# A change to a kernel

A Trainium2 kernel in Tile. Each change is traced through the code before it is run; then its result is given, and at the end why.

## The inputs

From the reference program:

~~~python
kernel_name = 'mk_adj_resnorm_d2_adj_512_afa544'
def setup_inputs(seed: int = 0):
    np.random.seed(seed)
    _w = jnp.asarray
    def _rec_inputs():
        import jax
        import jax.numpy as jnp
        _gk = jax.random.key(seed)
        x = -0.0002928 + 1 * jax.random.normal(jax.random.fold_in(_gk, 1), (64, 256, 512), jnp.float32)
        _a = jax.random.bernoulli(jax.random.fold_in(_gk, 2), 0.125, (256, 256))
        _af = _a.astype(jnp.float32)
        adj = _af
        return x, adj
    x, adj = _rec_inputs()
    def _L0_gnn_setup():
        import jax, jax.numpy as jnp
        import numpy as np
        B, N, D, H = (4, 2048, 512, 8)
        HD = D // H
        key = jax.random.key(seed)
        ks = jax.random.split(key, 10)
        x = jax.random.normal(ks[0], (B, N, D), dtype=jnp.float32)
        adj = (jax.random.uniform(ks[1], (N, N)) < 0.1).astype(jnp.float32)
        s = 1.0 / np.sqrt(D)
        Wq = jax.random.normal(ks[2], (D, D), dtype=jnp.float32) * s
        Wk = jax.random.normal(ks[3], (D, D), dtype=jnp.float32) * s
        Wv = jax.random.normal(ks[4], (D, D), dtype=jnp.float32) * s
        Wo = jax.random.normal(ks[5], (D, D), dtype=jnp.float32) * s
        bq = jnp.zeros((D,), jnp.float32)
        bk = jnp.zeros((D,), jnp.float32)
        bv = jnp.zeros((D,), jnp.float32)
        bo = jnp.zeros((D,), jnp.float32)
        return {'x': x, 'adj': adj, 'Wq': Wq, 'bq': bq, 'Wk': Wk, 'bk': bk, 'Wv': Wv, 'bv': bv, 'Wo': Wo, 'bo': bo}
    _L0_gnn_all = _L0_gnn_setup()
    _L0_gnn_in = {k: v for k, v in _L0_gnn_all.items() if k in ('Wq', 'bq', 'Wk', 'bk', 'Wv', 'bv', 'Wo', 'bo', )}
    del _L0_gnn_all
    def _L1_gnn_setup():
        import jax, jax.numpy as jnp
        import numpy as np
        B, N, D, O = (8, 4096, 512, 512)
        key = jax.random.key(seed)
        k1, k2, k3, k4 = jax.random.split(key, 4)
        x = jax.random.normal(k1, (B, N, D), dtype=jnp.float32)
        adj = jax.random.uniform(k2, (N, N), dtype=jnp.float32)
        weight = jax.random.normal(k3, (D, O), dtype=jnp.float32) * 0.02
        bias = jax.random.normal(k4, (O,), dtype=jnp.float32) * 0.02
        return {'x': x, 'adj': adj, 'weight': weight, 'bias': bias}
    _L1_gnn_all = _L1_gnn_setup()
    _L1_gnn_in = {k: v for k, v in _L1_gnn_all.items() if k in ('weight', 'bias', )}
    del _L1_gnn_all
    return {
        "x": x,
        "adj": adj,
        "L0_gnn_Wq": _L0_gnn_in["Wq"],
        "L0_gnn_bq": _L0_gnn_in["bq"],
        "L0_gnn_Wk": _L0_gnn_in["Wk"],
        "L0_gnn_bk": _L0_gnn_in["bk"],
        "L0_gnn_Wv": _L0_gnn_in["Wv"],
        "L0_gnn_bv": _L0_gnn_in["bv"],
        "L0_gnn_Wo": _L0_gnn_in["Wo"],
        "L0_gnn_bo": _L0_gnn_in["bo"],
        "L1_gnn_weight": _L1_gnn_in["weight"],
        "L1_gnn_bias": _L1_gnn_in["bias"],
    }
~~~

## The kernel

This version passes the check below. Parts that the changes do not touch are left out, as marked.

~~~python
import math
from contextlib import ExitStack
import concourse.bass as bass
import concourse.tile as tile
from concourse import mybir
from concourse.masks import make_identity
F32 = mybir.dt.float32
F32R = mybir.dt.float32r
I32 = mybir.dt.int32
AF = mybir.ActivationFunctionType
OP = mybir.AluOpType
AX = mybir.AxisListType
P = 128
H = 8
EPS = 1e-5
FINE = 4096.0
MASKED = -1000000000.0
RANGE = 1e15
def tile_adj_resnorm(tc, x, adj, wq, bq, wk, bk, wv, bv, wo, bo, w1, b1, out):
    good = fast(tc, x, adj, wq, bq, wk, bk, wv, bv, wo, bo, w1, b1, out)
    with tc.If(good < P):
        general(tc, x, adj, wq, bq, wk, bk, wv, bv, wo, bo, w1, b1, out)
def fast(tc, x, adj, wq, bq, wk, bk, wv, bv, wo, bo, w1, b1, out):
    nc = tc.nc
    B, N, D = x.shape
    HD = D // H
    DC = D // P
    NC = N // P
    NP = B // 2
    HF = D // 2
    assert B % 2 == 0 and B > 2 and D == 512 and N == 256 and HD == 64
    qscale = 1.0 / math.sqrt(HD)
    xc = x.rearrange("(t b) (c p) d -> t b c p d", b=2, p=P)
    xb = x.rearrange("(t b) (m i) (d q j) -> t d q i (b m) j", b=2, i=32, d=DC, q=4)
    xr = x.rearrange("(t b) (c p) d -> t p b c d", b=2, p=P)
    outr = out.rearrange("(t b) (c p) d -> t b p c d", b=2, p=P)
    ctx = ExitStack()
    pool = lambda name, bufs, **kw: ctx.enter_context(tc.tile_pool(name=name, bufs=bufs, **kw))
    cpool = pool("consts", 1)
# ... lines 40 to 46 stand in the diff
    qk = pool("qk", 3)
    four = pool("four", 4)
# ... lines 49 to 55 stand in the diff
            for q in range(4):
# ... lines 57 to 64 stand in the diff
        t = XC[0, i] = four.tile([P, D], F32, name="v")
# ... lines 66 to 89 stand in the diff
        return t
    def on_all(b, name):
# ... lines 92 to 117 stand in the diff
        for i, part in enumerate((high, low, diff)):
            nc.sync.dma_start(SCRATCH[name, i][:, k], part.bitcast(F32))
    LOADS = [(1 + n // 4, n % 4) for n in range(4 * NP - 4)]
    def load_next():
        if LOADS:
            load_x(*LOADS.pop(0))
    def cut_low(a, cut, low):
        nc.vector.tensor_scalar(cut.bitcast(I32), a.bitcast(I32), -int(FINE), None, op0=OP.bitwise_and)
# ... lines 126 to 137 stand in the diff
        load_next()
    bv_s = cpool.tile([P, DC], F32, name="bv")
    for d in range(DC):
        nc.sync.dma_start(bv_s[:, d:d + 1], bv.rearrange("(g h a i u) -> g a h i u", h=4, a=2, i=32, u=1)[d // 2, d % 2])
    bo_s, b1_s = on_all(bo, "bo"), on_all(b1, "b1")
    power = cpool.tile([P, 4], F32, name="power")
    nc.gpsimd.memset(power, -0.5)
    adjT = cpool.tile([P, NC, N], F32R, name="adjT")
    mask = adjT.bitcast(F32)
    acc = cpool.tile([P, N // 32], F32, name="acc")
    def adj_t():
        pt = ps_mm.tile([P, NC, N], F32, name="mm")
        for mc in range(NC):
            for c in range(NC):
                nc.tensor.transpose(pt[:, mc, c * P:(c + 1) * P], adj_s[:, c, mc * P:(mc + 1) * P], ident)
        nc.vector.tensor_copy(adjT, pt)
        square = one.tile([P, NC, N], F32, name="vc")
        nc.vector.tensor_tensor(square, adj_s, adj_s, op=OP.mult)
        nc.vector.tensor_tensor(square, square, adj_s, op=OP.not_equal)
        nc.vector.memset(acc, 0.0)
        nc.vector.tensor_reduce(acc[:, 0:1], square, AX.XY, OP.max)
        nc.vector.tensor_scalar(acc, acc, RANGE * RANGE, None, op0=OP.mult)
# ... lines 160 to 180 stand in the diff
        ready = [d for d in due if d[0] <= 0]
# ... lines 182 to 215 stand in the diff
            pt = ps_mm.tile([P, DC, P], F32, name="mm")
            if i == 0:
                for d in range(DC):
                    if d % 2 == 0:
                        t = qk.tile([P, 2, D], F32, name="kT")
                    XF[p, d] = t[:, d % 2]
            for d in range(DC):
                nc.tensor.transpose(pt[:, d, :], xs[:, d * P:(d + 1) * P], ident)
            for d in range(DC):
                to = XF[p, d][:, i * P:(i + 1) * P]
                if d % 2:
                    nc.scalar.activation(to, pt[:, d], AF.Copy)
                else:
                    nc.vector.tensor_copy(to, pt[:, d])
        else:
            if p > 1:
                XF[p, i] = xpool.tile([P, D], F32, name="xT")
                XC[p, i] = xs
            elif i % 2 == 0:
                t = four.tile([P, 2, D], F32, name="o")
                XF[p, i], XF[p, i + 1] = t[:, 0], t[:, 1]
            nc.vector.transpose(XF[p, i], xs)
            if p == 1:
                load_next()
# ... lines 240 to 295 stand in the diff
        for kc in range(NC):
            sc = [ps_at.tile([P, 2, N], F32, name="at") for s in range(2)]
            for a in range(2):
                for s in range(2):
                    r = slice(s * HD, (s + 1) * HD)
                    nc.tensor.matmul(sc[s][:, a, :], K[p, g][r, a, b, kc * P:(kc + 1) * P], Q[p, g][r, a, b, :],
                                     start=True, stop=True)
            e = E[p, u, kc] = one.tile([P, 2, 2, N], F32, name=f"e{kc}")
            for s in range(2):
                nc.scalar.activation(e[:, s], sc[s], AF.Exp, scale=qscale)
            later(1 + kc, masked, p, u, kc)
    def masked(p, u, kc):
        e = E[p, u, kc].rearrange("p s a n -> p (s a) n")
        nc.vector.tensor_tensor(e, e, mask[:, kc:kc + 1, :].to_broadcast([P, 4, N]), op=OP.mult)
        if kc:
            later(1, summed, p, u)
    def summed(p, u):
        sm = SM[p, u] = one.tile([P, 2, 2, N], F32, name="sm")
# ... lines 314 to 321 stand in the diff
        sm = SM.pop((p, u))
        at = ps_at.tile([P, 2, N], F32, name="at")
        for h in range(4):
            nc.tensor.matmul(at[h * 32:(h + 1) * 32, 0, :], ones, sm[:, h % 2, h // 2, :], start=True, stop=True)
        zc = one.tile([P, N], F32, name="zc")
        nc.scalar.activation(zc, at[:, 0, :], AF.Copy)
        at = ps_at.tile([P, 2, N], F32, name="at")
        for a in range(2):
            for kc in range(NC):
                for h in range(4):
                    col = g * HF + h * HD + a * 32
                    nc.tensor.matmul(at[h * 32:(h + 1) * 32, a, :], V[p, b][:, kc, col:col + 32],
                                     e[kc][:, h % 2, h // 2, :], start=kc == 0, stop=kc == NC - 1)
        vc = one.tile([P, 2, N], F32, name="vc")
        nc.scalar.activation(vc, at, AF.Copy)
        divided(p, u, vc, zc)
    def divided(p, u, vc, zc):
        g, b = UNITS[u]
        z = one.tile([P, N], F32, name="z")
        nc.vector.transpose(z, zc)
        z1 = z.rearrange("p (j k) -> p j k", k=32)[:, :, 0]
        rz = small.tile([P, N // 32], F32, name="rz")
# ... lines 344 to 431 stand in the diff
        pm = ps_mm.tile([P, 2, N], F32, name="mm")
        for j in range(2):
            for mc in range(NC):
# ... lines 435 to 568 stand in the diff
    with tc.manual_schedule(engines={mybir.EngineType.PE}):
        window(0)
# ... lines 571 to 576 stand in the diff
    least = one.tile([P, 1], F32, name="least")
    nc.vector.tensor_reduce(least, good, AX.X, OP.min)
    count = ps_mm.tile([P, 1], F32, name="mm")
    nc.tensor.matmul(count[0:32], ones, least, start=True, stop=True)
    n_good = one.tile([1, 1], mybir.dt.int32, name="n_good")
    nc.vector.tensor_copy(n_good, count[0:1])
    got = nc.values_load(n_good[0:1, 0:1], min_val=0, max_val=P,
# ... lines 584 to 586 left out
def general(tc, x, adj, wq, bq, wk, bk, wv, bv, wo, bo, w1, b1, out):
    nc = tc.nc
    B, N, D = x.shape
    DC, NC, G, HG = D // P, N // P, 2, H // 2
    xr = x.rearrange("b (c p) d -> b p c d", p=P)
    outr = out.rearrange("b (c p) d -> b p c d", p=P)
    with ExitStack() as ctx:
        cpool = ctx.enter_context(tc.tile_pool(name="g_consts", bufs=1))
        work = ctx.enter_context(tc.tile_pool(name="g_work", bufs=1))
        small = ctx.enter_context(tc.tile_pool(name="g_small", bufs=2))
        ps_sc = ctx.enter_context(tc.tile_pool(name="g_sc", bufs=1, space=bass.MemoryType.PSUM))
        ps_mm = ctx.enter_context(tc.tile_pool(name="g_mm", bufs=2, space=bass.MemoryType.PSUM))
        ident = cpool.tile([P, P], F32, name="g_ident")
        make_identity(nc, ident)
        def weights(w, name):
            t = cpool.tile([P, DC, D], F32, name=name)
            nc.sync.dma_start(t, w.rearrange("(c p) e -> p c e", p=P))
            return t
        def on_all(b, name):
            t = cpool.tile([P, D], F32, name=name)
            nc.sync.dma_start(t, b.partition_broadcast(P))
            return t
        def by_partition(b, name):
            t = cpool.tile([P, DC], F32, name=name)
            nc.sync.dma_start(t, b.rearrange("(c p) -> p c", p=P))
            return t
        wq_s, wk_s, wv_s = weights(wq, "g_wq"), weights(wk, "g_wk"), weights(wv, "g_wv")
        wo_s, w1_s = weights(wo, "g_wo"), weights(w1, "g_w1")
        bq_s, bk_s = by_partition(bq, "g_bq"), by_partition(bk, "g_bk")
        bv_s, bo_s, b1_s = on_all(bv, "g_bv"), on_all(bo, "g_bo"), on_all(b1, "g_b1")
        adj_s = cpool.tile([P, NC, N], F32, name="g_adj")
        nc.sync.dma_start(adj_s, adj.rearrange("(c p) m -> p c m", p=P))
        mask = cpool.tile([P, NC, N], F32, name="g_mask")
        nc.vector.tensor_scalar(mask, adj_s, -1.0, 1.0, op0=OP.mult, op1=OP.add)
        nc.vector.tensor_scalar(mask, mask, MASKED, None, op0=OP.mult)
        adjT = cpool.tile([P, NC, N], F32, name="g_adjT")
        pt = ps_mm.tile([P, NC, N], F32, name="g_mm")
# ... lines 624 to 627 left out
        power = cpool.tile([P, 1], F32, name="g_power")
        nc.gpsimd.memset(power, -0.5)
        def flipped(to, rows, c):
            pt = ps_mm.tile([P, DC, P], F32, name="g_mm")
            for d in range(DC):
                nc.tensor.transpose(pt[:, d, :], rows[:, c, d * P:(d + 1) * P], ident)
            nc.vector.tensor_copy(to[:, :, c * P:(c + 1) * P], pt)
        def product(left, right, n):
            pm = ps_mm.tile([P, n], F32, name="g_mm")
            for d in range(DC):
                nc.tensor.matmul(pm, left(d), right(d), start=d == 0, stop=d == DC - 1)
            return pm
        def layer_norm(y, res, pm):
            nc.vector.tensor_tensor(y, pm, res, op=OP.add)
            st = small.tile([P, nc.vector.BN_STATS_DIM], F32, name="g_st")
            nc.vector.bn_stats(st, y)
            mv = small.tile([P, nc.vector.BN_AGGR_DIM], F32, name="g_mv")
            nc.vector.bn_aggr(mv, st)
            ve = small.tile([P, 1], F32, name="g_ve")
            nc.vector.tensor_scalar(ve, mv[:, 1:2], EPS, None, op0=OP.add)
            rstd = small.tile([P, 1], F32, name="g_rstd")
            nc.gpsimd.tensor_tensor(rstd, ve, power, op=OP.pow)
            nc.vector.tensor_scalar(y, y, mv[:, 0:1], rstd, op0=OP.subtract, op1=OP.mult)
        with tc.For_i(0, B, 1) as i:
            X = work.tile([P, NC, D], F32, name="g_x")
            nc.sync.dma_start(X, xr[bass.ds(i, 1)].rearrange("o p c d -> p (o c) d"))
            XT = work.tile([P, DC, N], F32, name="g_xT")
            for c in range(NC):
                flipped(XT, X, c)
            QT = work.tile([P, DC, N], F32, name="g_qT")
            KT = work.tile([P, DC, N], F32, name="g_kT")
            for w, b, to in ((wq_s, bq_s, QT), (wk_s, bk_s, KT)):
                for c in range(DC):
                    pm = product(lambda d: w[:, d, c * P:(c + 1) * P], lambda d: XT[:, d, :], N)
                    nc.vector.tensor_scalar(to[:, c, :], pm, b[:, c:c + 1], None, op0=OP.add)
            nc.vector.tensor_scalar(QT, QT, 1.0 / math.sqrt(D // H), None, op0=OP.mult)
            V = work.tile([P, NC, D], F32, name="g_v")
            for c in range(NC):
                pm = product(lambda d: XT[:, d, c * P:(c + 1) * P], lambda d: wv_s[:, d, :], D)
                nc.vector.tensor_tensor(V[:, c, :], pm, bv_s, op=OP.add)
                nc.vector.tensor_tensor(X[:, c, :], X[:, c, :], bo_s, op=OP.add)
            O = work.tile([P, NC, D], F32, name="g_o")
            for c in range(NC):
                for g in range(G):
                    sc = ps_sc.tile([P, 2, HG // 2, N], F32, name="g_sc")
# ... lines 673 to 677 left out
                    e = work.tile([P, HG, N], F32, name="g_e")
                    nc.vector.tensor_tensor(e, sc.rearrange("p s a n -> p (s a) n"),
                                            mask[:, c:c + 1, :].to_broadcast([P, HG, N]), op=OP.add)
                    top = small.tile([P, HG], F32, name="g_top")
# ... lines 682 to 723 left out
def kernel(**inputs):
# ... lines 725 to 730 left out
    arrays, args = {}, []
    for name in _INS:
        a = _np.ascontiguousarray(inputs[name])
        arrays[f"in_{name}_dram"] = a
        args.append(nc.dram_tensor(f"in_{name}_dram", a.shape, _mybir.dt.from_np(a.dtype), kind="ExternalInput").ap())
    for i, (shape, dtype) in enumerate(_OUTS):
        dt = _mybir.dt.from_np(_np.dtype(dtype))
        args.append(nc.dram_tensor(f"out_{i}_dram", shape, dt, kind="ExternalOutput").ap())
# ... lines 739 to 743 left out
~~~

## The check

Each version is built for the chip and then run in the instruction-level simulator with its race detector on. The run must end, and the outputs must be finite and agree with the reference within bounds. A version can fail by a data race, a semaphore race, a deadlock, NaN or inf, wrong values, a read of memory that it has not written, or a refusal by the build. The simulator fills memory that was never written with NaN and refuses most reads of bytes that still belong to an earlier tile. Tile gives a tile its slot at its first write; tiles of one tag take their slots in the order in which the code first writes them, while other ready work may be reordered; a deadlock over slots is found when the kernel is built.

## Change 1, to the kernel above

~~~diff
--- before.py
+++ after.py
@@ -40,7 +40,9 @@
     xpool = pool("xp", 1)
     stage = pool("stage", 4)
     parts = pool("parts", 4)
-    wring = pool("wr", 5)
+    chunks = pool("chunks", 3)
+    differences = pool("differences", 4)
+    wring = pool("wr", 6)
     scratch = pool("scratch", 1, space=bass.MemoryType.DRAM)
     rpool = pool("rp", 2)
     one = pool("one", 1)
@@ -49,7 +51,7 @@
     small = pool("small", 2)
     ps_at = pool("ps_at", 4, space=bass.MemoryType.PSUM)
     ps_mm = pool("ps_mm", 4, space=bass.MemoryType.PSUM)
-    XC, R, XF, XG, XL, XD, Q, K, V, E, SM, O, HL, Y, ST = ({} for _ in range(15))
+    XC, R, XF, XG, XL, XD, Q, K, V, E, SM, O, HL, Y, ST, CP = ({} for _ in range(16))
     def load_x(p, i):
         if p < NP:
             t = XC[p, i] = stage.tile([P, D], F32, name="x")
@@ -57,8 +59,9 @@
                 nc.sync.dma_start(t[q * 32:(q + 1) * 32].rearrange("i (m j) -> i m j", j=32), xb[p, i, q])
     def load_r(p):
         if p < NP:
-            R[p] = rpool.tile([P, 2, NC, D], F32, name="r")
-            nc.sync.dma_start(R[p], xr[p])
+            t = rpool.tile([P, 2, NC, D], F32, name="r")
+            nc.sync.dma_start(t, xr[p])
+            R[p] = [t[:, b] for b in range(2)]
     ones = cpool.tile([P, 32], F32, name="ones")
     nc.gpsimd.memset(ones, 1.0)
     for i in range(4):
@@ -66,24 +69,6 @@
         nc.sync.dma_start(t, xc[0, i // 2, i % 2])
     ident = one.tile([P, P], F32, name="zc")
     make_identity(nc, ident)
-    W, B12 = {}, {}
-    def weights(name, w, b12, queue, by_head=False):
-        t = W[name] = cpool.tile([P, 7, 2, HF], F32, name="w" + name)
-        b12 = B12[name] = one.tile([P, 2, 2, HF], F32, name=b12)[:, 0]
-        for to, k, n in ((t[:, 0], 0, 0), (t[:, 1], 1, 0), (b12, 0, 1), (t[:, 2], 1, 1)):
-            quarter = w[k * HF:(k + 1) * HF, n * HF:(n + 1) * HF]
-            if by_head:
-                for a in range(2):
-                    queue.dma_start(to[:, a], quarter.rearrange("(h a i) e -> a h i e", h=4, a=2)[a])
-            else:
-                queue.dma_start(to, quarter.rearrange("(c p) e -> p c e", p=P))
-    def weight_sums(name):
-        t, b12 = W[name], B12[name]
-        b11, b21, b22, t1, t2, t3, t4 = (t[:, i] for i in range(7))
-        nc.vector.tensor_tensor(t1, b12, b11, op=OP.subtract)
-        nc.vector.tensor_tensor(t2, b22, t1, op=OP.subtract)
-        nc.vector.tensor_tensor(t3, b22, b12, op=OP.subtract)
-        nc.vector.tensor_tensor(t4, b21, t2, op=OP.subtract)
     def by_partition(b, name):
         t = cpool.tile([P, DC], F32, name=name)
         nc.sync.dma_start(t, b.rearrange("(c p) -> p c", p=P))
@@ -92,26 +77,36 @@
         t = cpool.tile([P, D], F32, name=name)
         nc.sync.dma_start(t, b.partition_broadcast(P))
         return t
-    STREAMED = dict(v=wv, q=wq, k=wk)
-    WP, SCRATCH = {}, {}
-    def load_w(name, p, i):
-        if p < NP:
-            t = wring.tile([P, DC, D], F32R, name="wr")
-            nc.gpsimd.dma_start(t, SCRATCH[name, i])
-            WP[name, p, i] = lambda k: t[:, k]
-    FIRST = {}
-    def first_weight(name, tiles, queue):
-        for k in range(DC):
-            FIRST[name, k] = tiles[k * len(tiles) // DC][:, k % (DC // len(tiles))]
-            SCRATCH[name, k] = scratch.tile([P, DC, D], F32, name=f"{name}{k}") if k < 3 else None
+    SOURCE = dict(v=wv, q=wq, k=wk, o=wo, l=w1)
+    WP, SCRATCH, RAW = {}, {}, {}
+    STREAM = [(name, p, i) for w in range(1, NP - 1) for name, p in
+              (("o", w - 1), ("v", w + 1), ("q", w + 1), ("k", w + 1),
+               *([("l", w - 1)] if w < NP - 2 else [("o", w), ("l", w - 1)])) for i in range(3)]
+    def load_w(n=1):
+        for _ in range(n):
+            if STREAM:
+                name, p, i = STREAM.pop(0)
+                t = wring.tile([P, DC, D], F32R, name="wr")
+                nc.gpsimd.dma_start(t, SCRATCH[name, i])
+                WP[name, p, i] = t
+    def raw_weight(name, tiles, queue):
+        for i in range(3):
+            SCRATCH[name, i] = scratch.tile([P, DC, D], F32, name=f"{name}{i}")
         n = DC // len(tiles)
         for i, t in enumerate(tiles):
-            queue.dma_start(t, STREAMED[name][i * n * P:(i + 1) * n * P].rearrange("(c p) e -> p c e", p=P))
+            for k in range(n):
+                RAW[name, i * n + k] = t[:, k]
+            w = SOURCE[name][i * n * P:(i + 1) * n * P]
+            if name == "o":
+                for a in range(n):
+                    queue.dma_start(t[:, a], w.rearrange("(h a i) e -> a h i e", h=4, a=2)[a])
+            else:
+                queue.dma_start(t, w.rearrange("(c p) e -> p c e", p=P))
     def split_w(name, k):
         high, low, diff = (parts.tile([P, D], F32R, name=n) for n in ("high", "low", "diff"))
-        cut = one.tile([P, D], F32, name="vc")
-        cut_low(FIRST[name, k], cut, low)
-        difference(FIRST[name, k], low, diff)
+        cut = one.tile([P, D], F32, name="cut")
+        cut_low(RAW[name, k], cut, low)
+        difference(RAW[name, k], low, diff)
         nc.scalar.activation(high, cut, AF.Copy)
         nc.scalar.activation(low, low.bitcast(F32), AF.Copy, scale=FINE)
         nc.scalar.activation(diff, diff.bitcast(F32), AF.Copy, scale=-1 / FINE)
@@ -126,12 +121,12 @@
         nc.vector.tensor_tensor(low, a, cut, op=OP.subtract)
     def difference(a, low, diff):
         nc.vector.scalar_tensor_tensor(diff, low.bitcast(F32), -(FINE + 1), a, op0=OP.mult, op1=OP.add)
-    first_weight("v", [four.tile([P, 2, D], F32, name="o") for _ in range(2)], nc.scalar)
+    raw_weight("v", [four.tile([P, 2, D], F32, name="o") for _ in range(2)], nc.scalar)
     nc.scalar.activation(small.tile([P, 1], F32, name="table"), ones[:, 0:1], AF.Exp)
     whole = lambda: [rpool.tile([P, DC, D], F32, name="r")]
-    first_weight("q", whole(), nc.sync)
+    raw_weight("q", whole(), nc.sync)
     bq_s, bk_s = by_partition(bq, "bq"), by_partition(bk, "bk")
-    first_weight("k", whole(), nc.sync)
+    raw_weight("k", whole(), nc.sync)
     adj_s = one.tile([P, NC, N], F32, name="sm")
     nc.sync.dma_start(adj_s, adj.rearrange("(c p) m -> p c m", p=P))
     for _ in range(4):
@@ -160,21 +155,13 @@
     def bv_wo():
         wide = one.tile([P, DC, P], F32, name="vc")
         nc.vector.tensor_copy(wide, bv_s[:, :, None].to_broadcast([P, DC, P]))
-        pm = ps_mm.tile([P, 2, HF], F32, name="mm")
-        t, b12 = W["o"], B12["o"]
-        for n, blocks in enumerate(((t[:, 0], t[:, 1]), (b12, t[:, 2]))):
-            for d in range(DC):
-                nc.tensor.matmul(pm[:, n, :], wide[:, d, :], blocks[d // 2][:, d % 2, :], start=d == 0,
-                                 stop=d == DC - 1)
-        nc.vector.tensor_tensor(bo_s, bo_s, pm.rearrange("p n e -> p (n e)"), op=OP.add)
+        pm = ps_mm.tile([P, D], F32, name="mm")
+        for d in range(DC):
+            nc.tensor.matmul(pm, wide[:, d, :], RAW["o", d], start=d == 0, stop=d == DC - 1)
+        nc.vector.tensor_tensor(bo_s, bo_s, pm, op=OP.add)
     due = []
     def later(n, f, *args):
         due.append([n, f, args])
-    at_slot = []
-    def flush():
-        for f, *args in at_slot:
-            f(*args)
-        at_slot.clear()
     def tick():
         for d in due:
             d[0] -= 1
@@ -182,34 +169,7 @@
         due[:] = [d for d in due if d[0] > 0]
         for _, f, args in ready:
             f(*args)
-    SEVEN = [("a11", 0, 0, True), ("a12", 1, 1, True), ("s2", 4, 0, False), ("s3", 5, 1, True),
-             ("s1", 3, 0, False), ("a22", 6, 1, False), ("s4", 2, 0, False)]
-    flat = lambda t: t.rearrange("p k b i -> p k (b i)")
-    def blocks(lo, hi, b=None):
-        cut = flat if b is None else lambda t: t[:, :, b, :]
-        return dict(a11=cut(lo[:, 0]), a21=cut(lo[:, 1]), a12=cut(hi[:, 0]), a22=cut(hi[:, 1]))
-    def row_sums(rows, sums):
-        a11, a21, a12, a22 = (rows[k] for k in ("a11", "a21", "a12", "a22"))
-        s1, s2, s4 = (sums[:, i] for i in range(3))
-        for i, args in enumerate(((s1, a21, a22, OP.add), (s2, s1, a11, OP.subtract), (a21, a11, a21, OP.subtract),
-                                  (s4, a12, s2, OP.subtract))):
-            later(i + 1, nc.vector.tensor_tensor, *args)
-        rows.update(s1=s1, s2=s2, s3=a21, s4=s4)
-        return rows
-    def sums_of(name):
-        return one.tile([P, 3, 2, HF], F32, name=name)
     BANKS = {}
-    def block_product(key, i, rows, w, weight_first):
-        name, t, bank, begins = SEVEN[i]
-        if begins:
-            BANKS[key, bank] = ps_mm.tile([P, 2, HF], F32, name="mm")
-        pm = BANKS[key, bank]
-        left, right = (w[:, t], rows[name]) if weight_first else (rows[name], w[:, t])
-        for j in range(left.shape[-1] // P):
-            for k in range(2):
-                nc.tensor.matmul(pm[:, j, :], left[:, k, j * P:(j + 1) * P], right[:, k, :],
-                                 start=begins and j == 0 and k == 0, stop=k == 1, skip_group_check=True)
-        return pm
     def x_t(p, i):
         xs = XC.pop((p, i))
         if p == 0:
@@ -240,56 +200,61 @@
     def x_parts(p, k):
         XG[p, k], XL[p, k] = (parts.tile([P, D], F32R, name=n) for n in ("high", "low"))
         cut_low(XF[p, k], XC[p, k], XL[p, k])
-        if k < 2:
-            later(2, x_high, p, k)
-        else:
-            at_slot.append((x_high, p, k))
+        later(1, x_high, p, k)
     def x_diff(p, k):
         XD[p, k] = parts.tile([P, D], F32R, name="diff")
         difference(XF.pop((p, k)), XL[p, k], XD[p, k])
     def x_high(p, k):
         nc.scalar.activation(XG[p, k], XC.pop((p, k)), AF.Copy)
         load_next()
-    def assembled(i, pm, out, first):
-        half, chunk = ((0, 0), (0, 0), (0, 1), (1, 1), (1, 1), (0, 1), (1, 0))[i]
-        to = out(half, chunk)
-        if i in (0, 2, 3, 6):
-            first(to, pm, half)
+    def chunk_parts(name, p, j):
+        a = (O if name == "o" else Y)[p, j // 2][:, j % 2].rearrange("p k i -> p (k i)")
+        cut = one.tile([P, D], F32, name="cut")
+        high, low = (chunks.tile([P, D], F32R, name=n) for n in ("chigh", "clow"))
+        diff = differences.tile([P, D], F32R, name="cdiff")
+        cut_low(a, cut, low)
+        difference(a, low, diff)
+        later(1, nc.scalar.activation, high, cut, AF.Copy)
+        CP[name, p, j] = high, low, diff
+    def operands(name, p, j, i, k):
+        if (name, p, i) in WP:
+            w = WP[name, p, i][:, k]
+            rows = CP[name, p, j][i][:, k * P:(k + 1) * P] if name in "ol" else (XG, XL, XD)[i][p, k]
         else:
-            nc.vector.tensor_tensor(to, to, pm, op=OP.add)
+            w, rows = RAW[name, k], XF[p, k]
+        if name in "vqk":
+            return (rows[:, j * P:(j + 1) * P], w) if name == "v" else (w[:, j * P:(j + 1) * P], rows)
+        return rows, w
+    def part_product(pm, name, p, j, i):
+        begins = (name, p, 1) in WP
+        for k in range(DC):
+            nc.tensor.matmul(pm, *operands(name, p, j, i, k), start=k == 0 and i == begins, stop=k == DC - 1,
+                             skip_group_check=True)
     def near(name, p, j):
         pm = BANKS[name, p, j] = ps_mm.tile([P, D], F32, name="mm")
-        if p < 2:
-            whole_product(pm, name, p, j)
-            return
-        for i, xs in enumerate((XG, XL)):
-            part_product(pm, name, p, j, i, xs)
-        nc.scalar.activation(pm, pm, AF.Copy, scale=1 + 1 / FINE)
-    def operands(name, j, rows, w):
-        left, right = (rows, w) if name == "v" else (w, rows)
-        return left[:, j * P:(j + 1) * P], right
-    def whole_product(pm, name, p, j):
-        for k in range(DC):
-            nc.tensor.matmul(pm, *operands(name, j, XF[p, k], FIRST[name, k]), start=k == 0, stop=k == DC - 1)
-    def part_product(pm, name, p, j, i, xs):
-        for k in range(DC):
-            nc.tensor.matmul(pm, *operands(name, j, xs[p, k], WP[name, p, i](k)), start=i == 0 and k == 0,
-                             stop=k == DC - 1, skip_group_check=True)
+        if (name, p, 1) in WP:
+            part_product(pm, name, p, j, 1)
+        part_product(pm, name, p, j, 0)
+        if (name, p, 1) in WP:
+            nc.scalar.activation(pm, pm, AF.Copy, scale=1 + 1 / FINE)
     def far(name, p, j):
         pm = BANKS.pop((name, p, j))
-        if p > 1:
-            part_product(pm, name, p, j, 2, XD)
-        if name == "v":
-            b, c = divmod(j, 2)
+        if (name, p, 2) in WP:
+            part_product(pm, name, p, j, 2)
+        b, c = divmod(j, 2)
+        if name in "ol":
+            r = R[p][b][:, c]
+            nc.vector.tensor_tensor(r, r, pm, op=OP.add)
+            stats(p, name == "l", j)
+        elif name == "v":
             if c == 0:
                 V[p, b] = four.tile([P, NC, D], F32, name="v")
             nc.scalar.activation(V[p, b][:, c], pm, AF.Copy)
-            return
-        T, bias = (K, bk_s) if name == "k" else (Q, bq_s)
-        g, a = divmod(j, 2)
-        if a == 0:
-            T[p, g] = qk.tile([P, 2, 2, N], F32, name=name + "T")
-        nc.scalar.activation(T[p, g][:, a].rearrange("p b i -> p (b i)"), pm, AF.Identity, bias=bias[:, j:j + 1])
+        else:
+            T, bias = (K, bk_s) if name == "k" else (Q, bq_s)
+            if c == 0:
+                T[p, b] = qk.tile([P, 2, 2, N], F32, name=name + "T")
+            nc.scalar.activation(T[p, b][:, c].rearrange("p b i -> p (b i)"), pm, AF.Identity, bias=bias[:, j:j + 1])
     UNITS = [(g, b) for g in range(2) for b in range(2)]
     def scores(p, u):
         g, b = UNITS[u]
@@ -314,8 +279,8 @@
         nc.vector.tensor_tensor(sm, E[p, u, 0], E[p, u, 1], op=OP.add)
     def values(p, u):
         g, b = UNITS[u]
-        if (p, g) not in O:
-            O[p, g] = four.tile([P, NC, 2, 2, P], F32, name="o")
+        if g == 0:
+            O[p, b] = four.tile([P, NC, DC, P], F32, name="o")
         while (p, u) not in SM:
             tick()
         e = [E.pop((p, u, kc)) for kc in range(NC)]
@@ -344,88 +309,63 @@
         nc.vector.reciprocal(rz, z1)
         rs = one.tile([P, N], F32, name="zc")
         nc.vector.transpose(rs, rz[:, :, None].to_broadcast([P, N // 32, 32]))
-        nc.vector.tensor_tensor(O[p, g][:, :, :, b, :].rearrange("p c a i -> p a c i"),
+        nc.vector.tensor_tensor(O[p, b][:, :, 2 * g:2 * g + 2].rearrange("p c a i -> p a c i"),
                                 vc.rearrange("p a (c i) -> p a c i", c=NC),
                                 rs.rearrange("p (c i) -> p c i", c=NC)[:, None].to_broadcast([P, 2, NC, P]), op=OP.mult)
         seen = small.tile([P, N // 32], F32, name="seen")
         nc.gpsimd.tensor_tensor(seen, rz, z1, op=OP.add)
         nc.gpsimd.tensor_tensor(acc, acc, seen, op=OP.add)
-        if p >= NP - 2:
-            if g == 1:
-                by_batch(p, 0, b, O[p, 0], O[p, 1])
-        elif u == 3:
-            O[p] = row_sums(blocks(O.pop((p, 0)), O.pop((p, 1))), sums_of("ys"))
     def biased(p, b, bias):
-        nc.vector.tensor_tensor(R[p][:, b], R[p][:, b], bias[:, None, :].to_broadcast([P, NC, D]), op=OP.add)
+        nc.vector.tensor_tensor(R[p][b], R[p][b], bias[:, None, :].to_broadcast([P, NC, D]), op=OP.add)
     def with_bo(p, b):
         biased(p, b, bo_s)
-    def stats(p, layer, b, c):
+    def stats(p, layer, j):
+        b, c = divmod(j, 2)
         if (p, layer) not in ST:
             ST[p, layer] = small.tile([P, 4, nc.vector.BN_AGGR_DIM], F32, name="mv")
         st = small.tile([P, nc.vector.BN_STATS_DIM], F32, name="st")
-        nc.vector.bn_stats(st, R[p][:, b, c, :])
-        nc.vector.bn_aggr(ST[p, layer][:, 2 * b + c, :], st)
-    def rstd_of(p, layer):
-        mv = ST[p, layer]
-        ve = small.tile([P, 4], F32, name="ve")
-        nc.vector.tensor_scalar(ve, mv[:, :, 1], EPS, None, op0=OP.add)
-        ST[p, layer, "r"] = rstd = small.tile([P, 4], F32, name="rstd")
-        nc.gpsimd.tensor_tensor(rstd, ve, power, op=OP.pow)
-        if layer:
-            at_slot.append((less_of, p))
-    def less_of(p):
-        less = ST[p, 1, "l"] = small.tile([P, 4], F32, name="less")
-        nc.vector.scalar_tensor_tensor(less, ST[p, 1][:, :, 0], -1.0, ST[p, 1, "r"], op0=OP.mult, op1=OP.mult)
-        for i in range(4):
-            later(3 + i, normed, p, i)
-    def normed(p, i):
-        rstd, less = ST[p, 1, "r"], ST[p, 1, "l"]
-        b, c = divmod(i, 2)
-        r = R[p][:, b, c, :]
-        nc.scalar.activation(r, r, AF.Identity, scale=rstd[:, i:i + 1], bias=less[:, i:i + 1])
-        if c:
-            nc.sync.dma_start(outr[p, b], R[p][:, b])
-        if i == 3:
-            del ST[p, 1], ST[p, 1, "r"], ST[p, 1, "l"]
+        nc.vector.bn_stats(st, R[p][b][:, c])
+        nc.vector.bn_aggr(ST[p, layer][:, j], st)
+        n = 4 if p < NP - 2 else 1
+        if (j + 1) % n == 0:
+            mv = ST[p, layer][:, j + 1 - n:j + 1]
+            ve = small.tile([P, n], F32, name=f"ve{n}")
+            nc.vector.tensor_scalar(ve, mv[:, :, 1], EPS, None, op0=OP.add)
+            rstd, less = (small.tile([P, n], F32, name=f"{what}{n}") for what in ("rstd", "less"))
+            nc.gpsimd.tensor_tensor(rstd, ve, power[:, 0:n], op=OP.pow)
+            later(1, less_of, p, layer, j + 1 - n, mv, rstd, less)
+    def less_of(p, layer, j, mv, rstd, less):
+        nc.vector.scalar_tensor_tensor(less, mv[:, :, 0], -1.0, rstd, op0=OP.mult, op1=OP.mult)
+        for i in range(rstd.shape[1]):
+            later(1 + i, normed, p, layer, j + i, rstd[:, i:i + 1], less[:, i:i + 1])
+    def normed(p, layer, j, rstd, less):
+        b, c = divmod(j, 2)
+        r = R[p][b][:, c]
+        nc.scalar.activation(r, r, AF.Identity, scale=rstd, bias=less)
+        if layer and p >= NP - 2:
+            nc.sync.dma_start(outr[p, b, :, c], r)
+        elif layer and c:
+            nc.sync.dma_start(outr[p, b], R[p][b])
+        if layer and j == 3:
             R.pop(p)
-            load_r(p + 2)
-    def normed_0(p):
-        rstd = ST.pop((p, 0, "r"))
-        mv = ST.pop((p, 0))
-        for i in range(4):
-            r = R[p][:, i // 2, i % 2, :]
-            nc.vector.tensor_scalar(r, r, mv[:, i, 0:1], rstd[:, i:i + 1], op0=OP.subtract, op1=OP.mult)
-        at_slot.extend((halves, p, 0, half) for half in range(2))
-    def onto_r(p, layer, i, rows, w):
-        pm = block_product("r", i, rows, w, False)
-        out = lambda half, c: R[p][:, :, c, half * HF:(half + 1) * HF]
-        assembled(i, pm, out, lambda to, pm, half: nc.vector.tensor_tensor(to, to, pm, op=OP.add))
-        if i >= 5:
-            for b in range(2):
-                stats(p, layer, b, 6 - i)
-        if i == 6:
-            rstd_of(p, layer)
-            if layer == 0:
-                later(1, normed_0, p)
-    def o_proj(p, i):
-        while p not in O:
-            tick()
-        onto_r(p, 0, i, O[p], W["o"])
+            if p + 2 < NP - 1:
+                load_r(p + 2)
+        if layer == 0 and c and (b == 0 or p >= NP - 2):
+            for half in range(2):
+                later(1 + half, halves, p, b, half)
     def halves(p, b, half):
-        if half == 0:
-            hl = one.tile([P, 2, NC, HF], F32R, name="hl")
-        elif p < NP - 2:
-            hl = one.tile([P, 3, NC, HF], F32R, name="ys")
+        if p < NP - 2 or b == 0:
+            hl = one.tile([P, 2, NC, HF], F32R, name=f"hl{half}")
         else:
-            hl = qk.tile([P, 2, NC, HF], F32R, name=("qT", "kT")[b])
+            hl = qk.tile([P, 2, NC, HF], F32R, name=("qT", "kT")[half])
         HL[p, b, half] = hl
-        r = R[p][:, b, :, half * HF:(half + 1) * HF]
+        r = R[p][b][:, :, half * HF:(half + 1) * HF]
         nc.scalar.activation(hl[:, 0], r, AF.Copy)
         nc.vector.tensor_tensor(hl[:, 1], r, hl[:, 0].bitcast(F32), op=OP.subtract)
     def adj_x(p, i):
         b, half = divmod(i, 2)
-        if b == 0:
-            Y[p, half] = four.tile([P, NC, 2, 2, P], F32, name="v" if p == NP - 2 else "o")
+        if half == 0:
+            Y[p, b] = four.tile([P, NC, DC, P], F32, name="o")
         while (p, b, half) not in HL:
             tick()
         hl = HL.pop((p, b, half))
@@ -435,134 +375,101 @@
                 for i in range(2):
                     nc.tensor.matmul(pm[:, j, :], hl[:, i, mc, j * P:(j + 1) * P], adjT[:, mc, :],
                                      start=mc == 0 and i == 0, stop=mc == NC - 1 and i == 1)
-        nc.scalar.activation(Y[p, half][:, :, :, b, :].rearrange("p c j i -> p j c i"), pm.rearrange("p j (c i) -> p j c i", c=NC), AF.Copy)
+        nc.scalar.activation(Y[p, b][:, :, 2 * half:2 * half + 2].rearrange("p c j i -> p j c i"), pm.rearrange("p j (c i) -> p j c i", c=NC), AF.Copy)
         if half:
             later(1, biased, p, b, b1_s)
         if p < NP - 2 and b == 0:
             later(1, halves, p, 1, half)
-        if p >= NP - 2:
-            if half:
-                by_batch(p, 1, b, Y[p, 0], Y[p, 1])
-        elif b and half:
-            Y[p] = row_sums(blocks(Y.pop((p, 0)), Y.pop((p, 1))), sums_of("ys"))
-    def last(p, i):
-        onto_r(p, 1, i, Y[p], W["1"])
-    PART = {}
-    def by_batch(p, layer, b, lo, hi):
-        if b == 0:
-            if (p, layer) == (NP - 1, 0):
-                PART[p, layer] = sums_of("ys")
-            else:
-                t = wring.tile([P, DC, D], F32, name="wr")
-                PART[p, layer] = t[:, 0:3].rearrange("p s (k e) -> p s k e", k=2)
-        PART[p, layer, b] = row_sums(blocks(lo, hi, b), PART[p, layer][:, :, :, b * P:(b + 1) * P])
-    def part(p, layer, b, i):
-        while (p, layer, b) not in PART:
-            tick()
-        pm = block_product(("r", b), i, PART[p, layer, b], W["o1"[layer]], False)
-        out = lambda half, c: R[p][:, b:b + 1, c, half * HF:(half + 1) * HF]
-        add = lambda to, pm, half: nc.vector.tensor_tensor(to, to, pm, op=OP.add)
-        assembled(i, pm[:, 0:1], out, add)
-        if i >= 5:
-            c = 6 - i
-            st = small.tile([P, nc.vector.BN_STATS_DIM], F32, name="st")
-            nc.vector.bn_stats(st, R[p][:, b, c])
-            mv = small.tile([P, nc.vector.BN_AGGR_DIM], F32, name="mv1")
-            nc.vector.bn_aggr(mv, st)
-            ve = small.tile([P, 1], F32, name="ve1")
-            nc.vector.tensor_scalar(ve, mv[:, 1:2], EPS, None, op0=OP.add)
-            rstd = small.tile([P, 1], F32, name="rstd1")
-            nc.gpsimd.tensor_tensor(rstd, ve, power[:, 0:1], op=OP.pow)
-            later(2, finished, p, layer, b, c, rstd, mv)
-    def finished(p, layer, b, c, rstd, mv):
-        r = R[p][:, b, c]
-        less = small.tile([P, 1], F32, name="less1")
-        nc.vector.scalar_tensor_tensor(less, mv[:, 0:1], -1.0, rstd, op0=OP.mult, op1=OP.mult)
-        nc.scalar.activation(r, r, AF.Identity, scale=rstd, bias=less)
-        if layer:
-            nc.sync.dma_start(outr[p, b, :, c], r)
-        elif c == 0:
-            for half in range(2):
-                halves(p, b, half)
-    def last_window():
-        p, q = NP - 2, NP - 1
-        chain = lambda p, layer, b: [(part, p, layer, b, i) for i in range(7)]
-        y = lambda p, b: [(adj_x, p, 2 * b), (adj_x, p, 2 * b + 1)]
-        mixed = lambda m, n: [f for pair in zip(m, n) for f in pair]
-        seq = [(values, p, 3), (flush,), (scores, q, 0)] + y(p, 0)
-        m, n = chain(p, 1, 0), chain(p, 0, 1)
-        seq += mixed(m[:2], n[:2]) + [(with_bo, q, 0), (values, q, 0), (scores, q, 2)] + mixed(m[2:], n[2:])
-        seq += [(with_bo, q, 1), (values, q, 2), (scores, q, 1)] + y(p, 1)
-        m, n = chain(p, 1, 1), chain(q, 0, 0)
-        seq += mixed(m[:2], n[:2]) + m[2:3] + [(values, q, 1), (scores, q, 3)]
-        seq += n[2:3] + m[3:4] + n[3:5] + m[4:5] + n[5:] + m[5:] + [(values, q, 3)] + y(q, 0)
-        m, n = chain(q, 1, 0), chain(q, 0, 1)
-        seq += n[:2] + m[:1] + n[2:4] + m[1:2] + n[4:] + m[2:5]
-        seq += mixed(y(q, 1), m[5:]) + chain(q, 1, 1)
-        for f, *args in seq:
-            f(*args)
-            tick()
-        while due:
-            tick()
+    LAGGED = []
+    def caught_up(n=0):
+        while len(LAGGED) > n:
+            name, p, j = LAGGED.pop(0)
+            far(name, p, j)
+            if j == 3 and (name, p, 2) in WP:
+                load_w()
+    def block(name, p, j):
+        near(name, p, j)
+        if j == 3 and (name, p, 0) in WP:
+            load_w(2)
+        LAGGED.append((name, p, j))
+        caught_up(2 if (name, p, 0) in WP else 0)
     def between(w):
-        pre = [w + 1] if w + 1 < NP else []
-        post = [w - 1] if w >= 1 else []
-        z = lambda f, n: [(f, p, i) for p in post for i in range(n)]
-        o, l, y = z(o_proj, 7), z(last, 7), z(adj_x, 4)
-        first, then = ([[(f, n, p, j) for j in range(4) for p in pre] for n in "vqk"] for f in (near, far))
-        bo_steps = [(with_bo, w, b) for b in range(2) if 0 <= w < NP]
+        ahead, behind = w + 1, w - 1
+        b = lambda name: [(block, name, behind if name in "ol" else ahead, j) for j in range(4)]
+        v, q, k, o, l = (b(n) for n in "vqkol")
+        c = lambda name, p: [(chunk_parts, name, p, j) for j in range(4)]
+        y = [(adj_x, behind, i) for i in range(4)]
+        bo_steps = [(with_bo, w, b) for b in range(2)]
         x_steps = [(x_t, w + 2, i) for i in range(4) if w + 2 < NP]
         x1 = [[s for f in (x_t, x_parts) for s in [(f, w + 2, i)] if w + 2 < NP] for i in range(4)]
         x2 = [[(x_diff, w + 2, i)] if w + 2 < NP else [] for i in range(4)]
-        x_all = [s for pair in zip(x1, x2) for s in pair[0] + pair[1]]
-        load = lambda *what: [(load_w, n, w + 1 + d, i) for n, d, i in what]
-        slot = [None]
-        if w < 1:
-            v, q, k = ([s for pair in zip(m, n) for s in pair] for m, n in zip(first, then))
+        slot, f1 = [None], [(caught_up, 1)]
+        f0 = [(caught_up,)]
+        split = lambda name: [(split_w, name, i) for i in range(4)]
+        mixed = lambda m, n: [s for pair in zip(m, n) for s in pair]
+        halves_tiles = lambda: [one.tile([P, 2, D], F32, name=f"hl{i}") for i in range(2)]
         if w == -1:
-            seq = [(x_t, 0, i) for i in range(4)]
-            split_v, split_q = ([(split_w, n, i) for i in range(4)] for n in "vq")
-            for i in range(4):
-                seq += v[2 * i:2 * i + 2] + split_v[i:i + 1]
-            for i in range(4):
-                seq += q[2 * i:2 * i + 2] + split_q[i:i + 1]
-            seq += [(adj_t,)]
-            for i in range(4):
-                seq += k[2 * i:2 * i + 2] + x_steps[i:i + 1]
-            return seq + load(("v", 2, 0), ("v", 2, 1), ("v", 2, 2), ("q", 2, 0), ("q", 2, 1))
+            raw_weight("o", halves_tiles(), nc.sync)
+            return [(x_t, 0, i) for i in range(4)] + mixed(v, split("v")) + mixed(q, split("q")) + [(adj_t,)] + \
+                mixed(k, x_steps)
         if w == 0:
-            weights("1", w1, "hl", nc.sync)
-            split_k = [(split_w, "k", i) for i in range(4)]
-            return slot + v + [(weight_sums, "1"), (weights, "o", wo, "hl", nc.sync, True)] + slot + q[:6] + split_k + \
-                slot + q[6:] + k[:2] + [(bv_wo,), (weight_sums, "o"), (load_r, 0)] + k[2:4] + slot + k[4:] + bo_steps + \
-                x_all + [(load_r, 1)]
-        (vn, qn, kn), (vf, qf, kf) = first, then
-        vn += load(("q", 0, 2), ("k", 0, 0))
-        vf += load(("k", 0, 1))
-        qn += load(("k", 0, 2), ("v", 1, 0))
-        qf += load(("v", 1, 1))
-        kn += load(("v", 1, 2), ("q", 1, 0))
-        kf += load(("q", 1, 1))
-        seq = slot + vn[:2] + vf[:1] + o[:1] + vf[1:2] + vn[2:3] + o[1:2] + vf[2:3] + vn[3:] + o[2:3] + vf[3:] + slot + \
-            o[3:4] + qn[:1] + o[4:5] + qf[:1] + qn[1:2] + o[5:6] + qf[1:2] + qn[2:3] + o[6:] + qn[3:] + qf[2:3] + slot + \
-            qf[3:] + y[:2] + kn[:1] + bo_steps[:1] + kn[1:2] + y[2:] + kf[:1] + kn[2:3] + kf[1:2] + bo_steps[1:] + \
-            l[:1] + kn[3:] + kf[2:3] + x1[0] + l[1:2] + kf[3:] + x2[0] + x1[1] + l[2:3] + x2[1] + x1[2]
-        if w < NP - 2:
-            return seq + slot + l[3:4] + x2[2] + l[4:5] + x1[3] + l[5:6] + x2[3] + l[6:]
-        o0 = [(part, w, 0, 0, i) for i in range(7)]
-        return seq + slot + l[3:4] + o0[:1] + l[4:5] + o0[1:3] + l[5:6] + o0[3:5] + l[6:] + o0[5:]
-    def window(w):
-        units = [(w - 1, 3)] + [(w, u) for u in range(4)]
-        for step in between(w):
+            return slot + mixed(v, split("o")) + [(bv_wo,)] + slot + q[:3] + split("k") + [(load_w, 6)] + \
+                [(lambda: raw_weight("l", halves_tiles(), nc.sync),)] + slot + q[3:] + k[:2] + split("l") + \
+                [(load_r, 0)] + slot + k[2:] + bo_steps + x1[0] + x2[0] + x1[1] + x2[1] + x1[2] + x2[2] + x1[3] + x2[3] + \
+                [(load_r, 1)] + c("o", w)[:2]
+        co, cl = c("o", behind), c("l", behind)
+        seq = slot + o[:1] + co[2:3] + o[1:2] + co[3:] + PENDING + o[2:] + v[:1] + slot + v[1:] + q[:2] + slot + q[2:] + f1 + \
+            y[:1] + f0 + y[1:2] + k[:1] + (cl[:1] if w < NP - 2 else []) + y[2:] + f0 + k[1:2] + \
+            (cl[1:2] if w < NP - 2 else []) + bo_steps + slot
+        PENDING[:] = x1[3] + x2[3]
+        if w == NP - 2:
+            co = c("o", w)
+            return seq + k[2:3] + co[:1] + k[3:] + co[1:2] + [(block, "o", w, 0)] + cl[:1] + [(block, "o", w, 1)] + cl[1:2]
+        seq += k[2:3] + cl[2:3] + k[3:] + x1[0] + l[:1] + f1 + x2[0] + x1[1] + x2[1] + l[1:2] + cl[3:] + \
+            l[2:3] + c("o", w)[:1] + x1[2] + x2[2] + l[3:] + c("o", w)[1:2]
+        return seq
+    PENDING = []
+    def slot(before, unit):
+        if before[0] >= 0:
+            values(*before)
+        scores(*unit)
+    def steps(seq, units):
+        for step in seq:
             if step is None:
                 before = units.pop(0)
-                if before[0] >= 0:
-                    values(*before)
-                flush()
-                scores(*units[0])
-            else:
-                f, *args = step
-                f(*args)
+                step = slot, before, units[0]
+            f, *args = step
+            f(*args)
+            if f in (block, slot, adj_x, values, split_w):
+                tick()
+    def window(w):
+        steps(between(w), [(w - 1, 3)] + [(w, u) for u in range(4)])
+    def last_window():
+        p, q = NP - 2, NP - 1
+        for name, r in (("o", p), ("l", p - 1)):
+            for i in range(3):
+                for to in range(r + 1, NP):
+                    WP[name, to, i] = WP[name, r, i]
+        def rows_of_q():
+            R[q] = [four.tile([P, NC, D], F32, name="v") for b in range(2)]
+            for b in range(2):
+                nc.sync.dma_start(R[q][b], xr[q][:, b])
+        pairs = {"r": p - 1, "p": p, "q": q}
+        def some(what):
+            for word in what.split():
+                if word == "slot":
+                    yield None
+                elif word[0] == "y":
+                    yield from ((caught_up,), *((adj_x, pairs[word[1]], 2 * int(word[2]) + i) for i in range(2)))
+                else:
+                    yield chunk_parts if word[0] == "c" else block, word[-3], pairs[word[-2]], int(word[-1])
+        bo_steps = [(with_bo, q, b) for b in range(2)]
+        seq = [None, (rows_of_q,), *some("lr0 cop2 lr1 cop3 op2 clr2 op3 clr3 slot yp0 yp1 lr2"), *bo_steps,
+               *some("slot coq0 lr3 coq1 oq0 clp0 oq1 clp1 slot lp0 clp2 lp1 clp3 yq0"), (values, q, 3),
+               *some("lp2 coq2 lp3 coq3 oq2 clq0 oq3"), (caught_up,), *some("clq1 lq0 lq1 yq1 clq2 clq3 lq2 lq3"),
+               (caught_up,)]
+        steps(seq, [(p, 3), (q, 0), (q, 2), (q, 1), (q, 3)])
+        while due:
             tick()
     with tc.manual_schedule(engines={mybir.EngineType.PE, mybir.EngineType.DVE}):
         window(-1)
@@ -571,6 +478,7 @@
     with tc.manual_schedule(engines={mybir.EngineType.PE, mybir.EngineType.Activation, mybir.EngineType.DVE}):
         for w in range(1, NP - 1):
             window(w)
+    with tc.manual_schedule(engines={mybir.EngineType.PE}):
         last_window()
     good = one.tile([P, N // 32], F32, name="good")
     nc.vector.tensor_scalar(good, acc, RANGE, None, op0=OP.is_le)
~~~

### Trace

1. The hunks in order.
   - Pools: `chunks` (3), `differences` (4), `wring` 5 to 6. A new dict `CP`. `R[p]` becomes a list of two views.
   - The seven-product scheme goes: `W`, `B12`, `weight_sums`, `SEVEN`, `row_sums`, `block_product`, `at_slot`/`flush`.
   - Streaming: `SOURCE`, `RAW`, `STREAM` and `raw_weight`. `load_w` now takes the next stream entry into tag `wr`. `split_w` uses tag `cut`.
   - `bv_wo` uses one [P, 512] bank over `RAW["o", d]`.
   - `chunk_parts` writes tags `cut`, `chigh`, `clow` and `cdiff`. `near`/`far`/`part_product` serve all five weights.
   - `O` and `Y` are kept per batch. `stats`/`less_of`/`normed` serve both layers. `halves` uses `hl0`/`hl1`, and `qT`/`kT` at the end.
   - Schedule: `LAGGED`, `block`, `between`, `PENDING`, `steps`, `last_window`. The last window is in a PE-only manual schedule.

2. Space. Gone are two `w` tiles of 7·2·256·4 = 14336 bytes, `ys` at 6144, and one 4096-byte `hl`: 38912 in all. Added are `chunks` 3·2·2048 = 12288, `differences` 8192, one more `wr` 8192, `cut` 2048, and `hl0`+`hl1` 8192: again 38912. The total does not grow.

3. Accumulation flags. `begins = (name, p, 1) in WP`, and the start test is `k == 0 and i == begins`. With parts, i=1 runs first and starts; i=0 and i=2 add. Without parts, i=0 starts and False == 0 holds. [P, 512] F32 is exactly one bank. The ACT rescale does not change the written bits, which the Trainium skill's PSUM page states, so part 2 adds onto the scaled sum. Consistent.

4. Weight ring, 6 slots. `load_w` 6 in window 0 brings o0 and v2. Their scratch tiles were written by `split_w` for "v" in window -1 and "o" in window 0, both earlier. After o's j=3 `near` two loads go (q2 parts 0 and 1), reusing slots whose part 0 and 1 reads are done; the third goes after `far`. The stream order o, v, q, k, l matches the consumption order. From window NP-2 on the order of first use is o(NP-3), v, q, k, o(NP-2), l(NP-3), and the stream's last trip lists the same. The aliases in `last_window` then cover the rest.

5. Raw tiles. Does `raw_weight("l")` overwrite "o" in `hl0`/`hl1` too early? The "o" readers are `split("o")` and `bv_wo`, both before the lambda in window 0. "v" sits in two `o` slots; `values(0, 0)`, which takes the fifth `o` tile, comes after all v blocks. "q" and "k" sit in `r`; `load_r` 0 follows q[3:], `load_r` 1 follows k. Each reuse comes later in the code than the last read.

6. `o` tiles in the middle, in the order of their first writes: O[w,0], O[w,1], Y[w-1,0], Y[w-1,1], then O[w+1,0]; chunks 0 and 1 of O[w,0] were cut at the end of window w. O[w,1] is cut at co2/co3 in window w+1, before O[w+1,1] at slot 3. At the end Y[q,1] takes Y[p,0], cut at clp0/clp1. No late reader.

7. PSUM `mm`: two lagged banks plus one new gives three of four; `adj_x` comes after `caught_up` 1 or 0. Room remains.

8. `cdiff` (4) is read in `far`, two blocks late. In a middle window co0 of the next product is the fifth after cl0..cl3; block l2 runs far l0 first. In NP-2 and after: co0, co1, cl0, cl1, and then cop2 after lr0, whose `caught_up(2)` does far o0. These close. `chigh`/`clow` (3) hold at most three unread chunks at a time.

9. `chigh` needs a writer before `near` reads it. In `chunk_parts` the high part is not written on the spot: `later(1, nc.scalar.activation, high, cut, AF.Copy)`. It is emitted only by a `tick()`, and `steps` ticks only `if f in (block, slot, adj_x, values, split_w)`, after the step. So does a ticking step lie between each chunk cut and its block?
   - Middle window: co1 at the window's end, then slot; co2, then o1, before o2; co3, then o2, before o3; cl0, then y; cl1, then slot; cl2, then k3; cl3, then l2. All have one.
   - Window NP-2: co0, then k3; co1, then o0; cl0, then o1; cl1, then the first slot of `last_window`. All have one.
   - `last_window`: cop2/lr1, cop3/op2, clr2/op3, clr3/slot, coq0/lr3, coq1/oq0, clp0/oq1, clp1/slot, clp2/lp1, clp3/yq0, coq2/lp3, coq3/oq2, clq0/oq3, clq1/lq0. All have one.
   - The tail: `"clq1 lq0 lq1 yq1 clq2 clq3 lq2 lq3"`. After yq1's two `adj_x` ticks come chunk_parts("l", q, 2), chunk_parts("l", q, 3) and block("l", q, 2) with no ticking step between.

10. Is there any hidden tick in step 9's tail? `chunk_parts` calls `cut_low`, `difference` and `later`; none ticks. `block` calls `near` first; `near` runs part 1 (clow, written), then part 0: `operands` finds ("l", q, 0) in `WP` through the alias loop and takes `CP["l", q, 2][0]`, the high tile. The only `while` loops that tick are in `values` and `adj_x`, not here. The tick follows the block, so both high copies are emitted after lq2's four part-0 matmuls. Those matmuls read a `chigh` tile that has had no write. clq3's copy does come before lq3.

11. Consequence. A tile gets its slot at its first write, and this read, emitted before that write, has no writer to depend on. At best it sees bytes of an earlier chunk in that slot. A second look at `cut`, one buffer: clq3's `cut_low` overwrites `cut` before clq2's delayed copy reads it as clq2's tile; the new `cut` tile needs the old one released by a reader emitted later in code. That is a further circular hazard in the same place, with DVE not manually ordered here.

12. Forecast. The read of clq2's high tile before any write is certain at build order, whatever the schedule. It is expected to surface first as a read of an unwritten tile. The `cut` wait could show as a deadlock, and the build could itself refuse the read; both are less likely to be the name given.

Verdict before the run: it reads memory that it has not written, or goes out of bounds (chance of passing: 5 in 100).

### Result

The version read memory that it had not written, or went out of bounds.

~~~text
RuntimeError: Attempt to read data for sbuf tensor chigh_25688 (id: 4363) accessed memory that's potentially conflicting with
  - chigh_25501 (line 213, 
~~~

## Trying a fix

Steps 9 to 11 found this fault. The message fits them: chigh_25688 is likely the high tile of clq2, read by lq2 while the slot still belongs to chigh_25501, likely that of coq3. The message breaks off after line 213. Both tail cuts need a tick.

~~~diff
--- before.py
+++ after.py
@@ -467,5 +467,6 @@
         seq = [None, (rows_of_q,), *some("lr0 cop2 lr1 cop3 op2 clr2 op3 clr3 slot yp0 yp1 lr2"), *bo_steps,
                *some("slot coq0 lr3 coq1 oq0 clp0 oq1 clp1 slot lp0 clp2 lp1 clp3 yq0"), (values, q, 3),
-               *some("lp2 coq2 lp3 coq3 oq2 clq0 oq3"), (caught_up,), *some("clq1 lq0 lq1 yq1 clq2 clq3 lq2 lq3"),
+               *some("lp2 coq2 lp3 coq3 oq2 clq0 oq3"), (caught_up,), *some("clq1 lq0 lq1 yq1 clq2"), (tick,),
+               *some("clq3"), (tick,), *some("lq2 lq3"),
                (caught_up,)]
         steps(seq, [(p, 3), (q, 0), (q, 2), (q, 1), (q, 3)])
~~~

The first tick emits clq2's high copy before clq3 takes the single `cut` buffer, the second emits clq3's before lq2. Both `chigh` tiles then have writers ahead of their matmuls. The order of matmuls, the space and the counts of tiles stay the same: clq3 takes clq0's `chigh` slot, read by lq0 earlier. What remains is a wrong value or race that the refused read hid. Chance of passing: 83 in 100.

The patched version passed the check.

The run confirms the cause at the tail; the patched version was not run on a chip. The patch cures the fault: clq2's high copy is now written ahead of lq2's reads. No part of the change is given up. "Both tail cuts need a tick" says too much: clq3's copy already came with the tick after lq2, before lq3. One tick before lq2 would do, and neither was tested alone.

## Why change 1 failed

The rule is the check's: most reads of bytes that still belong to an earlier tile are refused, this matmul's among them, and a tile owns its slot only from its first write. Before the change `last_window` called `tick()` after every step of its sequence, so no two steps ran without one between them. On a chip the matmuls of the failing version would multiply stale bytes, since the code places no write before them.

The trace in hindsight. The forecast was right; steps 9 and 10 decided it.

Step 10 is false in "The only `while` loops that tick are in `values` and `adj_x`": `last_window` also ends with `while due: tick()`. It runs after the whole sequence, so the finding stands.

Step 11 is false in "clq3's `cut_low` overwrites `cut` before clq2's delayed copy reads it" and in "a further circular hazard". clq3's `cut_low` waits for clq2's copy, but that copy waits for nothing of clq3. Window 0 ends with `c("o", w)[:2]`, two cuts with no tick between them and so the same order on the one `cut` buffer. The patched version keeps it and passed.

The result settles the doubt in step 12 between a refused read and a deadlock. The space total in step 2, 38912 both ways, recounts correctly.

To carry over. Where a change defers a tile's write to a queue that is run by later steps, go through the whole schedule, its tail included, and check that each deferred write is emitted before the step that reads it.
